# A change to a kernel

A Trainium2 kernel in Tile for eight cores. Each change is traced through the code before it is run; then its result is given, and at the end why.

## The inputs

From the reference program:

~~~python
kernel_name = 'mk_adj_resnorm_d4_adj_r2_09accc'
~~~

The reference program's inputs, by name, type and shape, before any split over the cores:

~~~text
x: bfloat16 [16, 512, 128]
adj: bfloat16 [512, 512]
L0_gnn_node_vec1: bfloat16 [512, 10]
L0_gnn_node_vec2: bfloat16 [10, 512]
L0_gnn_W: bfloat16 [896, 128]
L0_gnn_b: bfloat16 [128]
L1_gnn_W1: bfloat16 [256, 128]
L1_gnn_b1: bfloat16 [256]
L1_gnn_g1: bfloat16 [256]
L1_gnn_be1: bfloat16 [256]
L1_gnn_W2: bfloat16 [128, 256]
L1_gnn_b2: bfloat16 [128]
L1_gnn_g2: bfloat16 [128]
L1_gnn_be2: bfloat16 [128]
L2_gnn_Wg0: bfloat16 [128, 128]
L2_gnn_bg0: bfloat16 [128]
L2_gnn_Wg1: bfloat16 [128, 128]
L2_gnn_bg1: bfloat16 [128]
L2_gnn_Wih: bfloat16 [4, 512, 128]
L2_gnn_Whh: bfloat16 [4, 512, 128]
L2_gnn_bih: bfloat16 [4, 512]
L2_gnn_bhh: bfloat16 [4, 512]
L3_gnn_alpha_train: bfloat16 [512]
L3_gnn_w: bfloat16 [128, 128]
L3_gnn_d: bfloat16 [128]
L3_gnn_fc_in_w: bfloat16 [128, 128]
L3_gnn_fc_in_b: bfloat16 [128]
~~~

## The kernel

This version passes the check below.

~~~python
import math
from contextlib import ExitStack
from concourse import mybir
BF = mybir.dt.bfloat16
F32 = mybir.dt.float32
I32 = mybir.dt.int32
ALU = mybir.AluOpType
ACTF = mybir.ActivationFunctionType
AX = mybir.AxisListType
def input_shard_spec():
    return {"x": (("core_a", "core_b", "hbm"), None, None)}
def kernel(tc, ins, outs):
    nc = tc.nc
    out = outs[0]
    GROUPS = [list(range(8))]
    DT = 1.0 / 8.0
    EPS = 1e-5
    S128 = math.sqrt(128.0)
    V, A, P, TE = nc.vector, nc.scalar, nc.gpsimd, nc.tensor
    mm = nc.tensor.matmul
    GATE = [2, 0, 1, 3]
    with ExitStack() as es:
        sb = es.enter_context(tc.sbuf_pool(name="sb", bufs=1))
        wk = es.enter_context(tc.sbuf_pool(name="wk", bufs=2))
        pp = es.enter_context(tc.psum_pool(name="pp", bufs=1))
        es.enter_context(tc.manual_schedule())
        cnt = [0]
        def T(shape, dt, name):
            return sb.tile(shape, dt, name=name)
        def PS(bank, shape=(128, 512), dt=F32):
            cnt[0] += 1
            return pp.tile(list(shape), dt, name="ps%d" % cnt[0], offset=2048 * bank)
        A_sb = T([128, 4, 512], BF, "A_sb")
        xr = T([128, 2, 4, 128], BF, "xr")
        nv1 = T([128, 4, 10], BF, "nv1")
        nv2 = T([10, 512], BF, "nv2")
        W0 = T([128, 7, 128], BF, "W0")
        W1n = T([128, 2, 128], BF, "W1n")
        W2n = T([128, 256], BF, "W2n")
        Wg0 = T([128, 128], BF, "Wg0")
        Wg1 = T([128, 128], BF, "Wg1")
        Wihn = T([128, 4, 4, 128], BF, "Wihn")
        Whhn = T([128, 3, 4, 128], BF, "Whhn")
        w3 = T([128, 128], BF, "w3")
        fc = T([128, 128], BF, "fc")
        alp = T([128, 4], BF, "alp")
        b8 = T([128, 4, 128], BF, "b8")
        cols = T([128, 12], BF, "cols")
        adjv = ins["adj"].rearrange("(p t) m -> p t m", t=4)
        nc.sync.dma_start(out=nv1[:], in_=ins["L0_gnn_node_vec1"].rearrange("(p t) k -> p t k", t=4))
        nc.scalar.dma_start(out=nv2[:], in_=ins["L0_gnn_node_vec2"][:, :])
        nc.sync.dma_start(out=A_sb[:, 0:2, :], in_=adjv[:, 0:2, :])
        nc.scalar.dma_start(out=A_sb[:, 2:4, :], in_=adjv[:, 2:4, :])
        nc.sync.dma_start(out=xr[:], in_=ins["x"].rearrange("b (p t) d -> p b t d", t=4))
        nc.scalar.dma_start(out=W0[:], in_=ins["L0_gnn_W"].rearrange("(k d) o -> d k o", d=128))
        A.preload_act_table_set("natural_log_exp_and_others")
        idn = T([128, 128], BF, "idn")
        ones = T([128, 128], BF, "ones")
        nones = T([128, 1], BF, "nones")
        E4 = T([128, 4, 512], BF, "E4")
        onesw = T([128, 512], BF, "onesw")
        V.memset(idn[:], 0.0)
        V.memset(onesw[:], 1.0)
        V.memset(ones[:], 1.0)
        V.memset(E4[:], 0.0)
        V.memset(nones[:], -1.0)
        V.memset(b8[:], 0.0)
        P.affine_select(out=idn[:], in_=idn[:], compare_op=ALU.not_equal, fill=1.0, base=0,
                        pattern=[[-1, 128]], channel_multiplier=1)
        Cm = T([128, 128], BF, "Cm")
        P.tensor_scalar(Cm[:], idn[:], -1.0 / 128.0, None, ALU.add)
        P.affine_select(out=E4[:], in_=E4[:], compare_op=ALU.not_equal, fill=1.0, base=0,
                        pattern=[[1, 4], [-1, 512]], channel_multiplier=4)
        def col(name, j, n=1):
            nc.sync.dma_start(out=cols[:, j:j + n], in_=ins[name][:].rearrange("(c p) -> p c", p=128))
        col("L0_gnn_b", 0)
        nc.sync.dma_start(out=W1n[:], in_=ins["L1_gnn_W1"].rearrange("(c p) d -> p c d", p=128))
        nc.sync.dma_start(out=W2n[:], in_=ins["L1_gnn_W2"][:, :])
        nc.sync.dma_start(out=w3[:], in_=ins["L3_gnn_w"][:, :])
        col("L3_gnn_d", 9)
        nc.sync.dma_start(out=fc[:], in_=ins["L3_gnn_fc_in_w"][:, :])
        col("L1_gnn_g1", 1, 2)
        col("L1_gnn_be1", 3, 2)
        nc.sync.dma_start(out=Wihn[:], in_=ins["L2_gnn_Wih"].rearrange("q (g m) h -> m q g h", g=4))
        col("L3_gnn_fc_in_b", 10)
        col("L1_gnn_g2", 5)
        col("L1_gnn_be2", 6)
        nc.sync.dma_start(out=alp[:], in_=ins["L3_gnn_alpha_train"].rearrange("(p t) -> p t", t=4))
        nc.sync.dma_start(out=Wg0[:], in_=ins["L2_gnn_Wg0"][:, :])
        nc.sync.dma_start(out=Wg1[:], in_=ins["L2_gnn_Wg1"][:, :])
        col("L2_gnn_bg0", 7)
        col("L2_gnn_bg1", 8)
        nc.sync.dma_start(out=b8[0:4], in_=ins["L2_gnn_bih"].rearrange("q (g m) -> g q m", g=4))
        nc.sync.dma_start(out=b8[4:8], in_=ins["L2_gnn_bhh"].rearrange("q (g m) -> g q m", g=4))
        nc.sync.dma_start(out=Whhn[:], in_=ins["L2_gnn_Whh"][1:4].rearrange("q (g m) h -> m q g h", g=4))
        b0c, g1c, be1c, g2c, be2c = cols[:, 0:1], cols[:, 1:3], cols[:, 3:5], cols[:, 5:6], cols[:, 6:7]
        bg0c, bg1c, d3c, fcbc = cols[:, 7:8], cols[:, 8:9], cols[:, 9:10], cols[:, 10:11]
        def bc(ap, n=128):
            return ap.to_broadcast([128, n])
        def rep4(ap, k=4):
            return ap.unsqueeze(1).to_broadcast([ap.shape[0], k, 128])
        def rb(ap):
            return ap.unsqueeze(2).to_broadcast([128, ap.shape[1], 128])
        WihT = T([128, 4, 4, 128], BF, "WihT")
        WhhT = T([128, 3, 4, 128], BF, "WhhT")
        idf = T([128, 128], F32, "idf")
        wTf = T([128, 2, 128], F32, "wTf")
        dcl = T([128, 1], F32, "dcl")
        idc = T([128, 128], F32, "idc")
        M1 = T([128, 128], F32, "M1")
        M2 = T([128, 128], F32, "M2")
        M4 = T([128, 128], F32, "M4")
        Q = T([128, 9, 128], F32, "Q")
        fcf = T([128, 128], F32, "fcf")
        fcbf = T([128, 1], F32, "fcbf")
        ImM = T([128, 128], F32, "ImM")
        S = T([128, 8, 128], F32, "S")
        Fb = T([128, 9, 128], F32, "Fb")
        G = T([128, 9, 128], BF, "G")
        bin9 = T([128, 9], F32, "bin9")
        bef = T([128, 9, 128], F32, "bef")
        bet = T([128, 9, 128], BF, "bet")
        ind = T([128, 4, 256], BF, "ind")
        icol = T([128, 4], BF, "icol")
        Dg0 = T([128, 128], BF, "Dg0")
        ale = T([128, 4], F32, "ale")
        alcb = T([128, 4], BF, "alcb")
        PT = T([128, 4, 512], BF, "PT")
        tmpP = T([128, 4, 512], BF, "tmpP")
        CB = [float(math.comb(8, a)) for a in range(9)]
        def f_tr(W, D, q, bank, eng):
            p = PS(bank, (128, 4, 128), BF)
            for s in range(4):
                TE.transpose(p[:, s, :], W[:, q, GATE[s], :], idn[:])
            eng(out=D[:, q], in_=p[:])
        def f_c0():
            P.tensor_copy(out=idf[:], in_=idn[:])
            P.tensor_scalar(idc[:], idf[:], 1.0 - DT, None, ALU.mult)
            P.tensor_scalar(Q[:, 0, :], idf[:], -1.0 / 128.0, None, ALU.add)
            P.tensor_scalar(S[:, 7, :], Q[:, 0, :], DT, None, ALU.mult)
            for a in range(9):
                P.memset(bin9[:, a:a + 1], CB[a])
        def f_m2():
            p = PS(2, (128, 128))
            mm(p[:], lhsT=wTf[:, 1, :], rhs=wTf[:, 0, :], start=True, stop=True)
            V.scalar_tensor_tensor(out=M1[:], in0=p[:], scalar=DT, in1=idc[:], op0=ALU.mult, op1=ALU.add)
        def f_a():
            p = PS(3, (128, 2, 128))
            mm(p[:, 0, :], lhsT=M1[:], rhs=Q[:, 0, :], start=True, stop=True, skip_group_check=True)
            mm(p[:, 1, :], lhsT=M1[:], rhs=M1[:], start=True, stop=True, skip_group_check=True)
            A.copy(out=Q[:, 1, :], in_=p[:, 0, :])
            A.copy(out=M2[:], in_=p[:, 1, :])
        def f_b():
            p = PS(0, (128, 3, 128))
            mm(p[:, 0:2, :], lhsT=M2[:], rhs=Q[:, 0:2, :], start=True, stop=True, skip_group_check=True)
            mm(p[:, 2, :], lhsT=M2[:], rhs=M2[:], start=True, stop=True, skip_group_check=True)
            A.copy(out=Q[:, 2:4, :], in_=p[:, 0:2, :])
            A.copy(out=M4[:], in_=p[:, 2, :])
        def f_c():
            p = PS(1, (128, 4, 128))
            mm(p[:], lhsT=M4[:], rhs=Q[:, 0:4, :], start=True, stop=True)
            return lambda: A.copy(out=Q[:, 4:8, :], in_=p[:])
        def f_d():
            p = PS(6, (128, 128))
            mm(p[:], lhsT=M4[:], rhs=Q[:, 4, :], start=True, stop=True)
            V.tensor_copy(out=Q[:, 8, :], in_=p[:])
        def f_S(a, bank):
            p = PS(bank, (128, 128))
            mm(p[:], lhsT=ImM[:], rhs=S[:, a, :], start=True, stop=True)
            V.scalar_tensor_tensor(out=S[:, a - 1, :], in0=Q[:, 8 - a, :], scalar=DT * CB[a], in1=p[:],
                                   op0=ALU.mult, op1=ALU.add)
            if a == 1:
                P.tensor_add(out=S[:, 0, :], in0=S[:, 0, :], in1=Q[:, 0, :])
        def f_F(i, bank):
            p = PS(bank, (128, 3, 128))
            mm(p[:], lhsT=fcf[:], rhs=Q[:, 3 * i:3 * i + 3, :], start=True, stop=True)
            return lambda eng: eng(out=Fb[:, 3 * i:3 * i + 3, :], in_=p[:])
        def f_G(a):
            if a == 8:
                P.tensor_copy(out=G[:, 8, :], in_=Fb[:, 0, :])
            else:
                P.tensor_scalar(Fb[:, 8 - a, :], Fb[:, 8 - a, :], CB[a], None, ALU.mult)
                P.tensor_add(out=G[:, a, :], in0=Fb[:, 8 - a, :], in1=S[:, a, :])
        betc = T([128, 9], BF, "betc")
        def f_B0(bank):
            p = PS(bank, (128, 9))
            for k in range(9):
                mm(p[:, k:k + 1], lhsT=Q[:, k, :], rhs=fcbf[:], start=True, stop=True, skip_group_check=True)
            V.tensor_mul(out=betc[:], in0=p[:], in1=bin9[:])
        def f_B(i, bank, eng):
            p = PS(bank, (128, 3, 128))
            for j in range(3):
                mm(p[:, j, :], lhsT=bc(betc[:, 3 * i + j:3 * i + j + 1]), rhs=idn[:], start=True, stop=True,
                   skip_group_check=True)
            eng(out=bet[:, 3 * i:3 * i + 3, :], in_=p[:])
        def f_al():
            V.tensor_scalar(ale[:], ale[:], 1.0, None, ALU.add)
            V.reciprocal(ale[:], ale[:])
            V.tensor_scalar(alcb[:], ale[:], 0.5 * DT, None, ALU.mult)
        def f_ind():
            P.tensor_add(out=icol[:], in0=idn[:, 0:4], in1=idn[:, 4:8])
            for s in range(4):
                P.tensor_copy(out=ind[:, s, :], in_=bc(icol[:, GATE[s]:GATE[s] + 1], 256))
            P.tensor_mul(out=Dg0[:], in0=idn[:], in1=bc(bg0c))
        def f_PT(u):
            P.tensor_sub(out=tmpP[:, u, :], in0=AT[:, u, :], in1=E4[:, u, :])
            P.tensor_mul(out=PT[:, u, :], in0=tmpP[:, u, :], in1=al_bc[:])
        def warm(bank, n, w=512):
            p = PS(bank)
            for _ in range(n):
                mm(p[:, 0:w], lhsT=onesw[:, 0:128], rhs=onesw[:, 0:w], start=True, stop=True)
        f_c0()
        warm(7, 5, 384)
        nv1T = T([10, 4, 128], BF, "nv1T")
        p = PS(0, (128, 4, 128), BF)
        for t in range(4):
            TE.transpose(p[0:10, t, :], nv1[:, t, :], idn[:])
        V.tensor_copy(out=nv1T[:], in_=p[0:10])
        warm(7, 3, 256)
        mx = T([128, 4], F32, "mx")
        nmx = T([128, 4], F32, "nmx")
        ssum = T([128, 4], F32, "ssum")
        zs = []
        for t in range(4):
            p = PS(1 + t)
            mm(p[:], lhsT=nv1T[:, t, :], rhs=nv2[:], start=True, stop=True)
            z = T([128, 512], F32, "z%d" % t)
            V.tensor_scalar(z[:], p[:], 0.0, 0.0, ALU.max, ALU.max, accum_out=mx[:, t:t + 1])
            V.tensor_scalar(nmx[:, t:t + 1], mx[:, t:t + 1], -1.0, None, ALU.mult)
            zs.append(z)
        def expo(t):
            e = wk.tile([128, 512], BF, name="e")
            A.activation(e[:], zs[t][:], ACTF.Exp, bias=nmx[:, t:t + 1], accum_out=ssum[:, t:t + 1])
        AT = T([128, 4, 512], BF, "AT")
        pA = [PS(b, (128, 4, 128), BF) for b in (5, 6, 7, 0)]
        for t in range(4):
            for u in range(4):
                TE.transpose(pA[u][:, t, :], A_sb[:, t, u::4], idn[:])
        def evA(eng, u):
            eng(out=AT[:, u, :].rearrange("q (p t) -> q t p", t=4), in_=pA[u][:])
        expo(0)
        expo(1)
        evA(A.copy, 0)
        expo(2)
        evA(A.copy, 1)
        expo(3)
        evA(V.tensor_copy, 2)
        evA(V.tensor_copy, 3)
        xT = T([128, 2, 512], BF, "xT")
        p = PS(1, (128, 2, 4, 128), BF)
        for b in range(2):
            for t in range(4):
                TE.transpose(p[:, b, t, :], xr[:, b, t, :], idn[:])
        A.copy(out=xT[:, 0, :].rearrange("q (p t) -> q t p", t=4), in_=p[:, 0])
        pxT = p
        def bcast(cl, name, bank, eng):
            p = PS(bank)
            for t in range(4):
                mm(p[:], lhsT=bc(cl[:, t:t + 1]), rhs=E4[:, t, :], start=(t == 0), stop=(t == 3))
            r = T([128, 512], BF, name)
            eng(out=r[:], in_=p[:])
            return r
        wt = T([128, 5, 128], F32, "wt")
        P.tensor_add(out=wt[:, 0, :], in0=W0[:, 0, :], in1=idn[:])
        P.tensor_add(out=wt[:, 1:3, :], in0=W0[:, 1:3, :], in1=W0[:, 3:5, :])
        P.tensor_copy(out=wt[:, 3:5, :], in_=W0[:, 5:7, :])
        dj = T([128, 4, 128], BF, "dj")
        for t in range(4):
            P.tensor_mul(out=dj[:, t, :], in0=A_sb[:, t, t::4], in1=idn[:])
        P.tensor_scalar(dcl[:], d3c, 0.0, 1.0, ALU.max, ALU.min)
        wm = T([128, 5], F32, "wm")
        V.tensor_reduce(out=wm[:], in_=wt[:], op=ALU.add, axis=AX.X)
        V.tensor_scalar(wm[:], wm[:], -1.0 / 128.0, None, ALU.mult)
        Wc = T([128, 5, 128], BF, "Wc")
        P.tensor_tensor(out=Wc[:], in0=wt[:], in1=rb(wm[:]), op=ALU.add)
        AE = T([128, 4, 512], BF, "AE")
        for u in range(3):
            P.tensor_add(out=AE[:, u, :], in0=AT[:, u, :], in1=E4[:, u, :])
        rs = T([128, 4], F32, "rs")
        V.reciprocal(rs[:], ssum[:])
        a4 = T([128, 4], BF, "a4")
        V.tensor_mul(out=a4[:], in0=ssum[:], in1=rs[:])
        V.tensor_copy(out=xT[:, 1, :].rearrange("q (p t) -> q t p", t=4), in_=pxT[:, 1])
        s_bc = T([128, 512], BF, "s_bc")
        p = PS(2)
        for u in range(4):
            mm(p[:], lhsT=ones[:], rhs=AT[:, u, :], start=(u == 0), stop=(u == 3))
        A.copy(out=s_bc[:], in_=p[:])
        pd = PS(4, (128, 4))
        for t in range(4):
            for u in range(4):
                mm(pd[:, t:t + 1], lhsT=AT[:, u, t::4], rhs=ones[:, 0:1], start=(u == 0), stop=False)
            for u in range(4):
                mm(pd[:, t:t + 1], lhsT=A_sb[:, u, t::4], rhs=ones[:, 0:1], start=False, stop=False)
            mm(pd[:, t:t + 1], lhsT=dj[:, t, :], rhs=nones[:], start=False, stop=True)
        a_bc = bcast(a4, "a_bc", 3, A.copy)
        p_m1 = PS(1, (128, 128), BF)
        TE.transpose(p_m1[:], w3[:], idn[:])
        lnd = T([128, 4], F32, "lnd")
        dinv = T([128, 4], F32, "dinv")
        dinvb = T([128, 4], BF, "dinvb")
        A.activation(lnd[:], pd[:], ACTF.Ln, bias=1.0)
        A.activation(dinvb[:], lnd[:], ACTF.Exp, scale=-0.5)
        A.activation(dinv[:], lnd[:], ACTF.Exp, scale=-0.5)
        A.copy(out=wTf[:, 0, :], in_=p_m1[:])
        A.mul(wTf[:, 1, :], p_m1[:], dcl[:, 0:1])
        scl = T([128, 4, 2, 512], BF, "scl")
        for b in range(2):
            V.tensor_mul(out=scl[:, 0, b], in0=xT[:, b], in1=s_bc[:])
            V.tensor_mul(out=scl[:, 1, b], in0=scl[:, 0, b], in1=s_bc[:])
        for b in range(2):
            V.tensor_mul(out=scl[:, 2, b], in0=xT[:, b], in1=a_bc[:])
            V.tensor_mul(out=scl[:, 3, b], in0=scl[:, 2, b], in1=a_bc[:])
            if b == 0:
                V.tensor_add(out=AE[:, 3, :], in0=AT[:, 3, :], in1=E4[:, 3, :])
        x1 = T([128, 2, 4, 128], BF, "x1")
        x1d = T([128, 2, 4, 128], BF, "x1d")
        pl0 = [PS(5, (128, 4, 128)), PS(6, (128, 4, 128))]
        for b in range(2):
            mm(pl0[b][:], lhsT=bc(b0c), rhs=rep4(Cm[:]), start=True, stop=False, skip_group_check=True)
        def l0mm(b, ks):
            for k in ks:
                for t in range(4):
                    src = xT[:, b, t::4] if k == 0 else scl[:, k - 1, b, t::4]
                    mm(pl0[b][:, t, :], lhsT=src, rhs=Wc[:, k, :], start=False, stop=(t == 3 and k == 4),
                       skip_group_check=True)
        l0mm(0, (0,))
        l0mm(1, (0,))
        di_bc = bcast(dinvb, "di_bc", 7, A.copy)
        l0mm(0, (1, 2, 3, 4))
        l0mm(1, (1, 2, 3, 4))
        AH = T([128, 4, 512], BF, "AH")
        for u in (2, 3):
            P.tensor_mul(out=AH[:, u, :], in0=AE[:, u, :], in1=di_bc[:])
        V.tensor_mul(out=AH[:, 0:2, :], in0=AE[:, 0:2, :], in1=di_bc[:].unsqueeze(1).to_broadcast([128, 2, 512]))
        f_m2()
        P.tensor_sub(out=ImM[:], in0=idf[:], in1=M1[:])
        P.tensor_copy(out=fcf[:], in_=fc[:])
        P.tensor_copy(out=fcbf[:], in_=fcbc)
        f_ind()
        W12T = T([128, 4, 128], BF, "W12T")
        p = PS(0, (128, 4, 128), BF)
        for j, s in enumerate([W1n[:, 0, :], W1n[:, 1, :], W2n[:, 0:128], W2n[:, 128:256]]):
            TE.transpose(p[:, j, :], s, idn[:])
        pW12 = p
        def sumsq(p, n, eng, name):
            if eng is A:
                ss = T([128, n], F32, "ss" + name)
                for t in range(n):
                    j2 = wk.tile([128, 128], BF, name="j2a")
                    A.activation(j2[:], p[:, t, :], ACTF.Square, accum_out=ss[:, t:t + 1])
                return ss[:], 1.0 / 128.0
            st = T([128, n, 6], F32, "st" + name)
            mv = T([128, n, 2], F32, "mv" + name)
            for t in range(n):
                V.bn_stats(out=st[:, t, :], in_=p[:, t, :])
            for t in range(n):
                V.bn_aggr(out=mv[:, t, :], in_=st[:, t, :])
            return mv[:, :, 1], 1.0
        def rstd_act(r, ss, scale, n, name):
            l = wk.tile([128, n], F32, name="ln" + name)
            A.activation(l[:], ss, ACTF.Ln, scale=scale, bias=EPS)
            A.activation(r, l[:], ACTF.Exp, scale=-0.5)
        r0 = [T([128, 4], F32, "rl0_%d" % b) for b in range(2)]
        rd0 = [T([128, 4], F32, "rdl0_%d" % b) for b in range(2)]
        ss = [sumsq(pl0[0], 4, A, "l0"), sumsq(pl0[1], 4, V, "l0")]
        for b in range(2):
            rstd_act(r0[b][:], *ss[b], 4, "l0%d" % b)
            V.tensor_mul(out=rd0[b][:], in0=r0[b][:], in1=dinv[:])
            V.tensor_tensor(out=x1d[:, b], in0=pl0[b][:], in1=rb(rd0[b][:]), op=ALU.mult)
        A.copy(out=W12T[:], in_=pW12[:])
        f_a()
        warm(1, 4)
        snd1 = T([128, 2, 3], F32, "snd1")
        snd2 = T([128, 1, 3], F32, "snd2")
        P.memset(snd1[:], 1.0)
        P.memset(snd2[:], 1.0)
        agT = T([128, 2, 512], BF, "agT")
        pag = [PS(7), PS(0)]
        h1p = {}
        st1 = T([128, 2, 2, 6], F32, "st1")
        def agg1(b, us):
            for u in us:
                mm(pag[b][:], lhsT=x1d[:, b, u, :], rhs=AH[:, u, :], start=(u == 0), stop=(u == 3))
        def w1mm(b):
            for c in range(2):
                p = PS(3 + 2 * b + c)
                mm(p[:], lhsT=W12T[:, c, :], rhs=agT[:, b, :], start=True, stop=True)
                V.bn_stats(out=st1[:, c, b, :], in_=p[:])
                h1p[b, c] = p
        for b in range(2):
            V.tensor_tensor(out=x1[:, b], in0=pl0[b][:], in1=rb(r0[b][:]), op=ALU.mult)
        agg1(0, range(4))
        A.copy(out=agT[:, 0, :], in_=pag[0][:])
        agg1(1, range(3))
        w1mm(0)
        agg1(1, (3,))
        A.copy(out=agT[:, 1, :], in_=pag[1][:])
        A.activation(ale[:], alp[:], ACTF.Exp, scale=-1.0)
        w1mm(1)
        for c in range(2):
            V.bn_aggr(out=snd1[:, c, 1:3], in_=st1[:, c, :, :])
        def send(snd, n, name):
            rcv = T([128, 8, n, 3], F32, name)
            with tc.collective(replica_groups=GROUPS, shared_outs=[rcv[:]], sems=1) as cc:
                inc = cc.remote_dma_broadcast_einops(rcv[:].rearrange("p r c k -> p r (c k)"),
                                                     snd[:].rearrange("p c k -> p (c k)"),
                                                     remote_sem=cc.sems[0], repeat="R p f -> S p R f")
                cc.wait_inc(cc.sems[0], inc, acquire=[rcv[:]])
            return rcv
        def bn_scale(rcv, n, gam, bet, name):
            mv = T([128, n, 2], F32, name + "mv")
            for c in range(n):
                V.bn_aggr(out=mv[:, c, :], in_=rcv[:, :, c, :])
            rstd = T([128, n], F32, name + "r")
            l = T([128, n], F32, name + "l")
            A.activation(l[:], mv[:, :, 1], ACTF.Ln, bias=EPS)
            A.activation(rstd[:], l[:], ACTF.Exp, scale=-0.5)
            sc = T([128, n], F32, name + "sc")
            nsc = T([128, n], F32, name + "nsc")
            sh = T([128, n], F32, name + "sh")
            V.scalar_tensor_tensor(out=nsc[:], in0=rstd[:], scalar=-1.0, in1=gam, op0=ALU.mult, op1=ALU.mult)
            V.tensor_mul(out=sc[:], in0=rstd[:], in1=gam)
            for c in range(n):
                V.scalar_tensor_tensor(out=sh[:, c:c + 1], in0=mv[:, c, 0:1], scalar=nsc[:, c:c + 1],
                                       in1=bet[:, c:c + 1], op0=ALU.mult, op1=ALU.add)
            return sc, sh
        rcv1 = send(snd1, 2, "rcv1")
        f_tr(Wihn, WihT, 0, 1, A.copy)
        f_tr(Wihn, WihT, 1, 2, A.copy)
        f_b()
        f_tr(Wihn, WihT, 2, 7, V.tensor_copy)
        warm(1, 2)
        f_al()
        sc1, sh1 = bn_scale(rcv1, 2, g1c, be1c, "e1")
        oT = T([128, 2, 512], BF, "oT")
        st2 = T([128, 2, 6], F32, "st2")
        hh = T([128, 2, 2, 512], BF, "hh")
        hl = T([128, 2, 512], BF, "hl")
        fc_ev = f_c()
        po = [PS(7), PS(0)]
        for b in range(2):
            A.activation(hh[:, b, 0, :], h1p[b, 0][:], ACTF.Relu, bias=sh1[:, 0:1], scale=sc1[:, 0:1])
            V.tensor_scalar(hl[:, b, :], h1p[b, 1][:], sc1[:, 1:2], sh1[:, 1:2], ALU.mult, ALU.add)
            V.tensor_scalar(hh[:, b, 1, :], hl[:, b, :], 0.0, None, ALU.max)
            for c in range(2):
                mm(po[b][:], lhsT=W12T[:, 2 + c, :], rhs=hh[:, b, c, :], start=(c == 0), stop=(c == 1))
        fc_ev()
        for b in range(2):
            V.bn_stats(out=st2[:, b, :], in_=po[b][:])
            A.copy(out=oT[:, b, :], in_=po[b][:])
        V.bn_aggr(out=snd2[:, 0, 1:3], in_=st2[:])
        rcv2 = send(snd2, 1, "rcv2")
        px2 = [PS(3, (128, 4, 128)), PS(4, (128, 4, 128))]
        for b in range(2):
            mm(px2[b][:], lhsT=idn[:], rhs=x1[:, b], start=True, stop=False, skip_group_check=True)
        f_tr(Whhn, WhhT, 0, 5, V.tensor_copy)
        f_d()
        ev0 = f_F(0, 1)
        ev1 = f_F(1, 2)
        warm(5, 2)
        sc2, sh2 = bn_scale(rcv2, 1, g2c, be2c, "e2")
        ev0(A.copy)
        ev1(A.copy)
        SC = T([128, 128], BF, "SC")
        DC = T([128, 128], BF, "DC")
        V.tensor_scalar(SC[:], Cm[:], sc2[:, 0:1], None, ALU.mult)
        V.tensor_scalar(DC[:], Cm[:], sh2[:, 0:1], None, ALU.mult)
        x2 = T([128, 2, 4, 128], BF, "x2")
        for b in range(2):
            for t in range(4):
                mm(px2[b][:, t, :], lhsT=oT[:, b, t::4], rhs=SC[:], start=False, stop=False, skip_group_check=True)
            mm(px2[b][:], lhsT=ones[:], rhs=rep4(DC[:]), start=False, stop=True, skip_group_check=True)
        rx = [T([128, 4], F32, "rx2_%d" % b) for b in range(2)]
        al_bc = bcast(alcb, "al_bc", 0, V.tensor_copy)
        ev2 = f_F(2, 1)
        warm(2, 1)
        ssx = [sumsq(px2[0], 4, A, "x2"), sumsq(px2[1], 4, V, "x2")]
        for b in range(2):
            rstd_act(rx[b][:], *ssx[b], 4, "x2%d" % b)
            V.tensor_tensor(out=x2[:, b], in0=px2[b][:], in1=rb(rx[b][:]), op=ALU.mult)
        ev2(A.copy)
        hT = T([128, 2, 512], BF, "hT")
        ag = T([128, 2, 512], BF, "ag")
        h1 = T([128, 2, 512], BF, "h1")
        gr = T([128, 2, 4, 128], BF, "gr")
        pa = [PS(7), PS(2)]
        for b in range(2):
            for u in range(4):
                mm(pa[b][:], lhsT=x2[:, b, u, :], rhs=AT[:, u, :], start=(u == 0), stop=(u == 3))
            (A.copy if b == 0 else V.tensor_copy)(out=ag[:, b, :], in_=pa[b][:])
        pb = [PS(5), PS(6)]
        for b in range(2):
            mm(pb[b][:], lhsT=Dg0[:], rhs=s_bc[:], start=True, stop=False)
            mm(pb[b][:], lhsT=Wg0[:], rhs=ag[:, b, :], start=False, stop=True)
            A.activation(h1[:, b, :], pb[b][:], ACTF.Relu)
        pc = [PS(3, (128, 4, 128)), PS(4, (128, 4, 128))]
        for b in range(2):
            mm(pc[b][:], lhsT=bc(bg1c), rhs=rep4(idn[:]), start=True, stop=False, skip_group_check=True)
            for t in range(4):
                mm(pc[b][:, t, :], lhsT=h1[:, b, t::4], rhs=Wg1[:], start=False, stop=(t == 3), skip_group_check=True)
            (A.copy if b == 0 else V.tensor_copy)(out=gr[:, b], in_=pc[b][:])
        A.preload_act_table_set("sigmoid_and_others")
        pe = [PS(0), PS(1)]
        for b in range(2):
            for u in range(4):
                mm(pe[b][:], lhsT=gr[:, b, u, :], rhs=AT[:, u, :], start=(u == 0), stop=(u == 3))
            if b == 0:
                A.activation(hT[:, b, :], pe[b][:], ACTF.Relu)
            else:
                V.tensor_scalar(hT[:, b, :], pe[b][:], 0.0, None, ALU.max)
        HB = T([128, 2, 512], BF, "HB")
        units = []
        for b in range(2):
            us = []
            for half in range(2):
                sl = slice(256 * half, 256 * half + 256)
                us.append(dict(q=0, k=0, n=256, x=hT[:, b, sl], dst=HB[:, b, sl], last=True))
            for q, n, e in ((1, 256, 512), (2, 170, 510), (3, 128, 512)):
                for k in range(q + 1):
                    us.append(dict(q=q, k=k, n=n, x=HB[:, b, k:e:q + 1], dst=HB[:, b, q:e:q + 1], last=(k == q)))
            units.append(us)
        NU = len(units[0])
        def pre(b, i):
            if i >= NU:
                return
            u = units[b][i]
            n, q, k = u["n"], u["q"], u["k"]
            if q == 0:
                g = PS(2 * ((2 * i + b) % 3), (128, 4, 256))
            elif q < 3:
                g = PS(2 * (2 * b + i % 2), (128, 4, 256))
            else:
                g = PS(2 * b + i % 2, (128, 4, 128))
            u["g"] = g
            s = 3 if k == 0 else 2
            for lo, hi in ((0, 4),) if q == 3 else ((0, 2), (s, 4)):
                mm(g[:, lo:hi, 0:n], lhsT=b8[:, q, :], rhs=ind[:, lo:hi, 0:n], start=True, stop=False,
                   skip_group_check=True)
            if k > 0:
                for j in range(4):
                    mm(g[:, j, 0:n], lhsT=WihT[:, q, j, :], rhs=u["x"], start=False, stop=False, skip_group_check=True)
        def rec(b, i):
            u = units[b][i]
            g, n, q, k = u["g"], u["n"], u["q"], u["k"]
            for j in ((0, 1, 2, 3) if k else (0, 1, 3)):
                if k:
                    mm(g[:, j, 0:n], lhsT=WhhT[:, q - 1, j, :], rhs=units[b][i - 1]["h"], start=False,
                       stop=True, skip_group_check=True)
                else:
                    mm(g[:, j, 0:n], lhsT=WihT[:, q, j, :], rhs=u["x"], start=False, stop=True, skip_group_check=True)
        def gates(b, i):
            u = units[b][i]
            g, n, k = u["g"], u["n"], u["k"]
            gt = wk.tile([128, 256], BF, name="gt%d" % b)
            sg = wk.tile([128, 3, 256], BF, name="sg%d" % b)
            u["sg"] = sg
            A.activation(gt[:, 0:n], g[:, 0, 0:n], ACTF.Tanh)
            e = 3 if k else 2
            A.activation(sg[:, 0:e - 1, 0:n], g[:, 1:e, 0:n], ACTF.Sigmoid)
            c = wk.tile([128, 256], BF, name="c%d" % b)
            u["c"] = c
            if k:
                fcv = wk.tile([128, 256], BF, name="fc%d" % b)
                V.tensor_mul(out=c[:, 0:n], in0=sg[:, 0, 0:n], in1=gt[:, 0:n])
                V.tensor_mul(out=fcv[:, 0:n], in0=sg[:, 1, 0:n], in1=units[b][i - 1]["c"][:, 0:n])
                V.tensor_add(out=c[:, 0:n], in0=c[:, 0:n], in1=fcv[:, 0:n])
            else:
                V.tensor_mul(out=c[:, 0:n], in0=sg[:, 0, 0:n], in1=gt[:, 0:n])
        def outp(b, i, part=None):
            u = units[b][i]
            g, n = u["g"], u["n"]
            sg = u["sg"]
            if part != 1:
                A.activation(sg[:, 2, 0:n], g[:, 3, 0:n], ACTF.Sigmoid)
            if part == 0:
                return
            tcn = wk.tile([128, 256], BF, name="tc%d" % b)
            A.activation(tcn[:, 0:n], u["c"][:, 0:n], ACTF.Tanh)
            if u["last"]:
                V.tensor_mul(out=u["dst"], in0=sg[:, 2, 0:n], in1=tcn[:, 0:n])
            else:
                h = wk.tile([128, 256], BF, name="h%d" % b)
                V.tensor_mul(out=h[:, 0:n], in0=sg[:, 2, 0:n], in1=tcn[:, 0:n])
                u["h"] = h[:, 0:n]
        x3 = T([128, 2, 4, 128], BF, "x3")
        x3T = T([128, 2, 4, 128], BF, "x3T")
        mh = T([128, 8], F32, "mh")
        P.memset(mh[:], -0.5)
        st3 = T([128, 2, 4, 6], F32, "st3")
        mv3 = T([128, 2, 4, 2], F32, "mv3")
        ve3 = T([128, 2, 4], F32, "ve3")
        r3 = T([128, 2, 4], F32, "r3")
        p3 = {}
        def l_mm(b, ts, bank):
            p3[b, ts] = PS(bank, (128, len(ts), 128))
            for i, t in enumerate(ts):
                p = p3[b, ts][:, i, :]
                mm(p, lhsT=idn[:], rhs=x2[:, b, t, :], start=(i == 0), stop=False, skip_group_check=True)
                mm(p, lhsT=HB[:, b, t::4], rhs=Cm[:], start=False, stop=(i == len(ts) - 1), skip_group_check=True)
        def l_st(b, ts, t):
            V.bn_stats(out=st3[:, b, t, :], in_=p3[b, ts][:, t - ts[0], :])
        def l_ag(b, t):
            V.bn_aggr(out=mv3[:, b, t, :], in_=st3[:, b, t, :])
        def l_no(b, ts, t):
            V.tensor_scalar(x3[:, b, t, :], p3[b, ts][:, t - ts[0], :], r3[:, b, t:t + 1], None, ALU.mult)
        def l_tr(b, ts, bank, eng):
            p = PS(bank, (128, len(ts), 128), BF)
            for i, t in enumerate(ts):
                TE.transpose(p[:, i, :], x3[:, b, t, :], idn[:])
            eng(out=x3T[:, b, ts[0]:ts[-1] + 1, :], in_=p[:])
        T012, T3 = (0, 1, 2), (3,)
        VC = V.tensor_copy
        def fl(i, pos):
            if pos == 0:
                if i == 6:
                    f_B0(4)
                elif i == 7:
                    l_mm(0, T012, 6)
                    l_mm(1, T012, 7)
                    f_S(7, 4)
                elif i == 8:
                    f_S(5, 4)
                    l_st(1, T012, 0)
                elif i == 9:
                    f_S(3, 4)
                    f_B(1, 5, VC)
                elif i == 10:
                    f_S(1, 4)
                    l_no(0, T012, 2)
                    l_no(1, T012, 0)
            else:
                if i == 7:
                    for t in T012:
                        l_st(0, T012, t)
                    f_S(6, 5)
                elif i == 8:
                    l_st(1, T012, 1)
                    l_st(1, T012, 2)
                    for b in range(2):
                        for t in T012:
                            l_ag(b, t)
                    P.tensor_scalar(ve3[:, :, 0:3], mv3[:, :, 0:3, 1], EPS, None, ALU.add)
                    P.tensor_tensor(out=r3[:, :, 0:3], in0=ve3[:, :, 0:3],
                                    in1=mh[:, 0:6].rearrange("p (b t) -> p b t", b=2), op=ALU.pow)
                    f_S(4, 5)
                    f_B(0, 5, VC)
                elif i == 9:
                    f_S(2, 5)
                    l_no(0, T012, 0)
                    l_no(0, T012, 1)
        for u in range(4):
            f_PT(u)
        order = [(0, 0), (0, 1), (1, 0), (1, 1)]
        for b, i in order[:3]:
            pre(b, i)
            rec(b, i)
        f_tr(Wihn, WihT, 3, 6, VC)
        f_tr(Whhn, WhhT, 1, 7, VC)
        for j, (b, i) in enumerate(order):
            gates(b, i)
            outp(b, i, part=0)
            if j == 0:
                pre(1, 1)
                rec(1, 1)
                f_tr(Whhn, WhhT, 2, 6, VC)
            if j > 0:
                outp(*order[j - 1], part=1)
            if j == 2:
                pre(0, 2)
            if j == 3:
                rec(0, 2)
        outp(1, 1, part=1)
        pre(1, 2)
        for i in range(2, NU):
            if i > 2:
                rec(0, i)
            gates(0, i)
            rec(1, i)
            gates(1, i)
            pre(0, i + 1)
            pre(1, i + 1)
            fl(i, 0)
            outp(0, i)
            outp(1, i)
            fl(i, 1)
        for a in range(8, -1, -1):
            f_G(a)
        A.preload_act_table_set("natural_log_exp_and_others")
        l_tr(0, T012, 6, VC)
        l_mm(0, T3, 4)
        l_mm(1, T3, 5)
        warm(3, 3)
        l_st(0, T3, 3)
        l_st(1, T3, 3)
        l_ag(0, 3)
        l_ag(1, 3)
        l_no(1, T012, 1)
        l_no(1, T012, 2)
        A.activation(ve3[:, :, 3], mv3[:, :, 3, 1], ACTF.Ln, bias=EPS)
        A.activation(r3[:, :, 3], ve3[:, :, 3], ACTF.Exp, scale=-0.5)
        l_no(0, T3, 3)
        l_no(1, T3, 3)
        l_tr(1, T012, 7, A.copy)
        l_tr(0, T3, 6, A.copy)
        l_tr(1, T3, 7, A.copy)
        f_B(2, 5, VC)
        fin = T([128, 2, 4, 128], BF, "fin")
        every = T([128, 8, 2, 4, 128], BF, "every")
        outv = out.rearrange("(r b) (p t) d -> b p r t d", b=2, t=4)
        for b in range(2):
            Zp = None
            for a in range(8, -1, -1):
                base = 4 * b + 2 * (a % 2)
                ps = [PS(base + h, (128, 2, 128)) for h in range(2)]
                def tl(t):
                    return ps[t // 2][:, t % 2, :]
                for t in range(4):
                    mm(tl(t), lhsT=x3T[:, b, t, :], rhs=G[:, a, :], start=(t % 2 == 0), stop=(a == 8),
                       skip_group_check=True)
                if a < 8:
                    order = [(u, t) for u in (0, 1) for t in range(3)]
                    order += [(u, t) for u in (2, 3) for t in range(2)]
                    order += [(u, 2) for u in (2, 3)] + [(u, 3) for u in range(4)]
                    for u, t in order:
                        mm(tl(t), lhsT=PT[:, u, t::4], rhs=Zp[:, u, :], start=False, stop=(u == 3),
                           skip_group_check=True)
                Z = wk.tile([128, 4, 128], BF if a > 0 else F32, name="Z%d" % (a > 0))
                for h in range(2):
                    V.tensor_tensor(out=Z[:, 2 * h:2 * h + 2, :], in0=ps[h][:], in1=rep4(bet[:, 8 - a, :], 2), op=ALU.add)
                Zp = Z
            sf = T([128, 4], F32, "sf%d" % b)
            rf = T([128, 4], F32, "rf%d" % b)
            for t in range(4):
                j2 = wk.tile([128, 128], BF, name="j3%d" % (t % 2))
                if t < 2:
                    A.activation(j2[:], Zp[:, t, :], ACTF.Square, accum_out=sf[:, t:t + 1])
                else:
                    V.scalar_tensor_tensor(out=j2[:], in0=Zp[:, t, :], scalar=1.0, in1=Zp[:, t, :], op0=ALU.mult,
                                           op1=ALU.mult, accum_out=sf[:, t:t + 1])
            rstd_act(rf[:], sf[:], 1.0 / 128.0, 4, "f")
            for t in range(4):
                if t < 2:
                    V.tensor_scalar(fin[:, b, t, :], Zp[:, t, :], rf[:, t:t + 1], None, ALU.mult)
                else:
                    A.mul(fin[:, b, t, :], Zp[:, t, :], rf[:, t:t + 1])
            with tc.collective(replica_groups=GROUPS, shared_outs=[every[:, :, b]], sems=1) as cc:
                inc = cc.remote_dma_broadcast_einops(every[:, :, b].rearrange("p r t d -> p r (t d)"),
                                                     fin[:, b].rearrange("p t d -> p (t d)"),
                                                     remote_sem=cc.sems[0], repeat="R p f -> S p R f")
                cc.wait_inc(cc.sems[0], inc, acquire=[every[:, :, b]])
            for hf in range(2):
                rr = slice(4 * hf, 4 * hf + 4)
                (nc.sync if hf == 0 or b == 0 else nc.scalar).dma_start(out=outv[b][:, rr], in_=every[:, rr, b])
~~~

## The check

Each version is built for the chip and then run in the instruction-level simulator with its race detector on. The run must end, and the outputs must be finite and agree with the reference within bounds. A version can fail by a data race, a semaphore race, a deadlock, NaN or inf, wrong values, a read of memory that it has not written, or a refusal by the build. The simulator fills memory that was never written with NaN and refuses most reads of bytes that still belong to an earlier tile. Tile gives a tile its slot at its first write; tiles of one tag take their slots in the order in which the code first writes them, while other ready work may be reordered; a deadlock over slots is found when the kernel is built. The race detector takes semaphore waits and drains, with what follows from them, as order. Queue order serves between TensorE's matmuls and transposes, except in the row-tile case below; on another engine it does not order a compute instruction's write after an earlier compute instruction's read, whatever the distance. It also counts as data races, when nothing orders them, two engines on one PSUM bank and 32-partition quadrant, reads included; two matmuls from different row tiles of one tiling mode into one bank and quadrant; and two Pool instructions in which different Q7 cores both read or both write the same 16 partitions, the cores being counted from each operand's start partition. A wait on an engine's compute instruction covers its earlier compute instructions. Most reads of SBUF or PSUM bytes last written under another tensor's name are refused, padding included.

## Change 1, to the kernel above

~~~diff
--- before.py
+++ after.py
@@ -132,7 +132,7 @@
             p = PS(bank, (128, 4, 128), BF)
             for s in range(4):
                 TE.transpose(p[:, s, :], W[:, q, GATE[s], :], idn[:])
-            eng(out=D[:, q], in_=p[:])
+            return lambda e=eng: e(out=D[:, q], in_=p[:])
         def f_c0():
             P.tensor_copy(out=idf[:], in_=idn[:])
             P.tensor_scalar(idc[:], idf[:], 1.0 - DT, None, ALU.mult)
@@ -157,7 +157,7 @@
             A.copy(out=Q[:, 2:4, :], in_=p[:, 0:2, :])
             A.copy(out=M4[:], in_=p[:, 2, :])
         def f_c():
-            p = PS(1, (128, 4, 128))
+            p = PS(2, (128, 4, 128))
             mm(p[:], lhsT=M4[:], rhs=Q[:, 0:4, :], start=True, stop=True)
             return lambda: A.copy(out=Q[:, 4:8, :], in_=p[:])
         def f_d():
@@ -167,10 +167,12 @@
         def f_S(a, bank):
             p = PS(bank, (128, 128))
             mm(p[:], lhsT=ImM[:], rhs=S[:, a, :], start=True, stop=True)
-            V.scalar_tensor_tensor(out=S[:, a - 1, :], in0=Q[:, 8 - a, :], scalar=DT * CB[a], in1=p[:],
-                                   op0=ALU.mult, op1=ALU.add)
-            if a == 1:
-                P.tensor_add(out=S[:, 0, :], in0=S[:, 0, :], in1=Q[:, 0, :])
+            def ev():
+                V.scalar_tensor_tensor(out=S[:, a - 1, :], in0=Q[:, 8 - a, :], scalar=DT * CB[a], in1=p[:],
+                                       op0=ALU.mult, op1=ALU.add)
+                if a == 1:
+                    P.tensor_add(out=S[:, 0, :], in0=S[:, 0, :], in1=Q[:, 0, :])
+            return ev
         def f_F(i, bank):
             p = PS(bank, (128, 3, 128))
             mm(p[:], lhsT=fcf[:], rhs=Q[:, 3 * i:3 * i + 3, :], start=True, stop=True)
@@ -182,11 +184,12 @@
                 P.tensor_scalar(Fb[:, 8 - a, :], Fb[:, 8 - a, :], CB[a], None, ALU.mult)
                 P.tensor_add(out=G[:, a, :], in0=Fb[:, 8 - a, :], in1=S[:, a, :])
         betc = T([128, 9], BF, "betc")
+        Qb = T([128, 9, 128], BF, "Qb")
         def f_B0(bank):
             p = PS(bank, (128, 9))
             for k in range(9):
-                mm(p[:, k:k + 1], lhsT=Q[:, k, :], rhs=fcbf[:], start=True, stop=True, skip_group_check=True)
-            V.tensor_mul(out=betc[:], in0=p[:], in1=bin9[:])
+                mm(p[:, k:k + 1], lhsT=Qb[:, k, :], rhs=fcbc, start=True, stop=True, skip_group_check=True)
+            return lambda: V.tensor_mul(out=betc[:], in0=p[:], in1=bin9[:])
         def f_B(i, bank, eng):
             p = PS(bank, (128, 3, 128))
             for j in range(3):
@@ -396,6 +399,7 @@
         w1mm(0)
         agg1(1, (3,))
         A.copy(out=agT[:, 1, :], in_=pag[1][:])
+        evS = f_S(7, 1)
         A.activation(ale[:], alp[:], ACTF.Exp, scale=-1.0)
         w1mm(1)
         for c in range(2):
@@ -408,10 +412,11 @@
                                                      remote_sem=cc.sems[0], repeat="R p f -> S p R f")
                 cc.wait_inc(cc.sems[0], inc, acquire=[rcv[:]])
             return rcv
-        def bn_scale(rcv, n, gam, bet, name):
+        def bn_scale(rcv, n, gam, bet, name, mid):
             mv = T([128, n, 2], F32, name + "mv")
             for c in range(n):
                 V.bn_aggr(out=mv[:, c, :], in_=rcv[:, :, c, :])
+            mid()
             rstd = T([128, n], F32, name + "r")
             l = T([128, n], F32, name + "l")
             A.activation(l[:], mv[:, :, 1], ACTF.Ln, bias=EPS)
@@ -426,18 +431,23 @@
                                        in1=bet[:, c:c + 1], op0=ALU.mult, op1=ALU.add)
             return sc, sh
         rcv1 = send(snd1, 2, "rcv1")
-        f_tr(Wihn, WihT, 0, 1, A.copy)
-        f_tr(Wihn, WihT, 1, 2, A.copy)
+        evS()
+        evt0 = f_tr(Wihn, WihT, 0, 1, A.copy)
+        evt1 = f_tr(Wihn, WihT, 1, 2, A.copy)
+        evt0()
         f_b()
-        f_tr(Wihn, WihT, 2, 7, V.tensor_copy)
-        warm(1, 2)
+        evt1()
+        evt = f_tr(Wihn, WihT, 2, 7, V.tensor_copy)
+        evt()
         f_al()
-        sc1, sh1 = bn_scale(rcv1, 2, g1c, be1c, "e1")
+        evS = f_S(6, 1)
+        warm(2, 2)
+        fc_ev = f_c()
+        sc1, sh1 = bn_scale(rcv1, 2, g1c, be1c, "e1", evS)
         oT = T([128, 2, 512], BF, "oT")
         st2 = T([128, 2, 6], F32, "st2")
         hh = T([128, 2, 2, 512], BF, "hh")
         hl = T([128, 2, 512], BF, "hl")
-        fc_ev = f_c()
         po = [PS(7), PS(0)]
         for b in range(2):
             A.activation(hh[:, b, 0, :], h1p[b, 0][:], ACTF.Relu, bias=sh1[:, 0:1], scale=sc1[:, 0:1])
@@ -446,26 +456,32 @@
             for c in range(2):
                 mm(po[b][:], lhsT=W12T[:, 2 + c, :], rhs=hh[:, b, c, :], start=(c == 0), stop=(c == 1))
         fc_ev()
+        evS = f_S(5, 1)
         for b in range(2):
             V.bn_stats(out=st2[:, b, :], in_=po[b][:])
             A.copy(out=oT[:, b, :], in_=po[b][:])
         V.bn_aggr(out=snd2[:, 0, 1:3], in_=st2[:])
         rcv2 = send(snd2, 1, "rcv2")
+        evS()
         px2 = [PS(3, (128, 4, 128)), PS(4, (128, 4, 128))]
         for b in range(2):
             mm(px2[b][:], lhsT=idn[:], rhs=x1[:, b], start=True, stop=False, skip_group_check=True)
-        f_tr(Whhn, WhhT, 0, 5, V.tensor_copy)
+        f_tr(Whhn, WhhT, 0, 5, V.tensor_copy)()
         f_d()
         ev0 = f_F(0, 1)
+        evS = f_S(4, 5)
         ev1 = f_F(1, 2)
-        warm(5, 2)
-        sc2, sh2 = bn_scale(rcv2, 1, g2c, be2c, "e2")
+        warm(6, 2)
+        sc2, sh2 = bn_scale(rcv2, 1, g2c, be2c, "e2", evS)
         ev0(A.copy)
         ev1(A.copy)
         SC = T([128, 128], BF, "SC")
         DC = T([128, 128], BF, "DC")
         V.tensor_scalar(SC[:], Cm[:], sc2[:, 0:1], None, ALU.mult)
         V.tensor_scalar(DC[:], Cm[:], sh2[:, 0:1], None, ALU.mult)
+        evS = f_S(3, 5)
+        evS()
+        P.tensor_copy(out=Qb[:], in_=Q[:])
         x2 = T([128, 2, 4, 128], BF, "x2")
         for b in range(2):
             for t in range(4):
@@ -473,18 +489,22 @@
             mm(px2[b][:], lhsT=ones[:], rhs=rep4(DC[:]), start=False, stop=True, skip_group_check=True)
         rx = [T([128, 4], F32, "rx2_%d" % b) for b in range(2)]
         al_bc = bcast(alcb, "al_bc", 0, V.tensor_copy)
+        evS = f_S(2, 5)
         ev2 = f_F(2, 1)
-        warm(2, 1)
+        evB0 = f_B0(2)
         ssx = [sumsq(px2[0], 4, A, "x2"), sumsq(px2[1], 4, V, "x2")]
         for b in range(2):
             rstd_act(rx[b][:], *ssx[b], 4, "x2%d" % b)
             V.tensor_tensor(out=x2[:, b], in0=px2[b][:], in1=rb(rx[b][:]), op=ALU.mult)
-        ev2(A.copy)
+            if b == 0:
+                ev2(A.copy)
+        evS()
+        evB0()
         hT = T([128, 2, 512], BF, "hT")
         ag = T([128, 2, 512], BF, "ag")
         h1 = T([128, 2, 512], BF, "h1")
         gr = T([128, 2, 4, 128], BF, "gr")
-        pa = [PS(7), PS(2)]
+        pa = [PS(7), PS(0)]
         for b in range(2):
             for u in range(4):
                 mm(pa[b][:], lhsT=x2[:, b, u, :], rhs=AT[:, u, :], start=(u == 0), stop=(u == 3))
@@ -494,6 +514,7 @@
             mm(pb[b][:], lhsT=Dg0[:], rhs=s_bc[:], start=True, stop=False)
             mm(pb[b][:], lhsT=Wg0[:], rhs=ag[:, b, :], start=False, stop=True)
             A.activation(h1[:, b, :], pb[b][:], ACTF.Relu)
+        f_S(1, 2)()
         pc = [PS(3, (128, 4, 128)), PS(4, (128, 4, 128))]
         for b in range(2):
             mm(pc[b][:], lhsT=bc(bg1c), rhs=rep4(idn[:]), start=True, stop=False, skip_group_check=True)
@@ -613,27 +634,19 @@
         VC = V.tensor_copy
         def fl(i, pos):
             if pos == 0:
-                if i == 6:
-                    f_B0(4)
-                elif i == 7:
+                if i == 7:
                     l_mm(0, T012, 6)
                     l_mm(1, T012, 7)
-                    f_S(7, 4)
                 elif i == 8:
-                    f_S(5, 4)
                     l_st(1, T012, 0)
-                elif i == 9:
-                    f_S(3, 4)
-                    f_B(1, 5, VC)
                 elif i == 10:
-                    f_S(1, 4)
                     l_no(0, T012, 2)
                     l_no(1, T012, 0)
             else:
                 if i == 7:
                     for t in T012:
                         l_st(0, T012, t)
-                    f_S(6, 5)
+                    f_B(0, 5, VC)
                 elif i == 8:
                     l_st(1, T012, 1)
                     l_st(1, T012, 2)
@@ -643,30 +656,35 @@
                     P.tensor_scalar(ve3[:, :, 0:3], mv3[:, :, 0:3, 1], EPS, None, ALU.add)
                     P.tensor_tensor(out=r3[:, :, 0:3], in0=ve3[:, :, 0:3],
                                     in1=mh[:, 0:6].rearrange("p (b t) -> p b t", b=2), op=ALU.pow)
-                    f_S(4, 5)
-                    f_B(0, 5, VC)
+                    f_B(1, 5, VC)
                 elif i == 9:
-                    f_S(2, 5)
                     l_no(0, T012, 0)
                     l_no(0, T012, 1)
         for u in range(4):
             f_PT(u)
+        for a in range(8, -1, -1):
+            f_G(a)
         order = [(0, 0), (0, 1), (1, 0), (1, 1)]
         for b, i in order[:3]:
             pre(b, i)
             rec(b, i)
-        f_tr(Wihn, WihT, 3, 6, VC)
-        f_tr(Whhn, WhhT, 1, 7, VC)
+        e1 = f_tr(Wihn, WihT, 3, 6, VC)
+        e2 = f_tr(Whhn, WhhT, 1, 7, VC)
         for j, (b, i) in enumerate(order):
             gates(b, i)
             outp(b, i, part=0)
             if j == 0:
+                e1()
                 pre(1, 1)
                 rec(1, 1)
-                f_tr(Whhn, WhhT, 2, 6, VC)
+                e3 = f_tr(Whhn, WhhT, 2, 6, VC)
+                warm(7, 5)
+            if j == 1:
+                e2()
             if j > 0:
                 outp(*order[j - 1], part=1)
             if j == 2:
+                e3()
                 pre(0, 2)
             if j == 3:
                 rec(0, 2)
@@ -684,8 +702,6 @@
             outp(0, i)
             outp(1, i)
             fl(i, 1)
-        for a in range(8, -1, -1):
-            f_G(a)
         A.preload_act_table_set("natural_log_exp_and_others")
         l_tr(0, T012, 6, VC)
         l_mm(0, T3, 4)
@@ -704,7 +720,6 @@
         l_tr(1, T012, 7, A.copy)
         l_tr(0, T3, 6, A.copy)
         l_tr(1, T3, 7, A.copy)
-        f_B(2, 5, VC)
         fin = T([128, 2, 4, 128], BF, "fin")
         every = T([128, 8, 2, 4, 128], BF, "every")
         outv = out.rearrange("(r b) (p t) d -> b p r t d", b=2, t=4)
~~~

### Trace

1. Hunks in order.
   - `f_tr` returns its evacuation as a closure.
   - `f_c` moves from bank 1 to bank 2.
   - `f_S` returns `ev`.
   - `Qb` (BF, [128,9,128], 2304 bytes) is added; `f_B0` takes `Qb` and `fcbc` and returns a closure.
   - `f_S(7,1)` is issued before `w1mm(1)`.
   - `bn_scale` gains `mid`.
   - Around the two sends, `f_tr`, `f_S(6,1)`, `f_c`, `f_S(5,1)`, `f_S(4,5)`, `f_S(3,5)` and the `Qb` copy are placed.
   - `f_S(2,5)` and `f_B0(2)` are placed, `pa` becomes banks 7 and 0, and `f_S(1,2)` follows `pb`.
   - `fl` loses `f_S` and `f_B0`; `f_B(0)` and `f_B(1)` come one trip earlier.
   - `f_G` moves before the recurrent loop.
   - `e1`, `e2`, `e3` split the transposes, and `warm(7, 5)` is added.
   - The final `f_B(2, 5, VC)` is removed.

2. Is the S recursion in order? `f_S(a)` reads `S[a]` and `Q[8-a]`, and writes `S[a-1]`.
   - a=7: `S[7]` comes from `f_c0`; `Q[1]` comes from `f_a`. Its `evS()` runs after the first send.
   - a=6: the matmul follows that, and `Q[2]` comes from `f_b`. Its ev is `mid` in "e1".
   - a=5: `S[5]` is written, and `Q[3]` comes from `f_b`.
   - a=4: `Q[4]` comes from `fc_ev()`, called earlier. Its ev is `mid` in "e2".
   - a=3, 2, 1 use `Q[5]`, `Q[6]`, `Q[7]`, all from `fc_ev`.
   - `S[0]` gets its `tensor_add` inside the a=1 ev.
   Each operand is written before its read.

3. Do banks 1 and 2 survive until the delayed evacuations?
   - Bank 1: `f_S(7,1)`, then `evS()`, then the `f_tr` q=0 tile, `evt0()`, `f_S(6,1)`, `mid`, `f_S(5,1)`, `evS()`, `f_F(0,1)`, `ev0`, `f_F(2,1)`, `ev2`, then `pe[1]`. Each tile is read before the next is written.
   - Bank 2: `f_tr` q=1, `evt1()`, `warm(2,2)`, `f_c`, `fc_ev()`, `f_F(1,2)`, `ev1`, `f_B0(2)`, `evB0()`, `f_S(1,2)` with its ev called at once. The lines are sequential, and Tile adds the waits between engines.

4. Banks 5, 6, 7 and 0 before the recurrent part. `f_tr(Whhn,...,0,5)` is evacuated at once, then `f_S(4,5)`, `mid`, `f_S(3,5)` with `evS()`, `f_S(2,5)` with `evS()`, then `pb[0]`. `warm(6,2)` follows `f_d`'s copy. `pa[1]` on bank 0 follows the copy of `al_bc`, and `pe[0]` on bank 0 follows the copy of `pa[1]` into `ag`. These close.

5. Is `Qb` legal and written? `P.tensor_copy(out=Qb[:], in_=Q[:])` is SBUF to SBUF on GpSimd, after `f_d` wrote `Q[8]`. `f_B0` then pairs bf16 `Qb[:, k, :]` with bf16 `fcbc`, 9 columns of one bank, each a closed single-matmul group. The space growth of 2304 bytes is small. This closes.

6. `f_G` moved early: it reads `Fb[0..8]` (from `ev0`, `ev1`, `ev2`) and `S[0..7]`. All are issued before it, and `G` is read only in the final loop. This closes too.

7. Bank 7 in the recurrent start. `e2 = f_tr(Whhn, WhhT, 1, 7, VC)` writes a tile at bank 7 and leaves its copy pending. Trip j=0: `gates(0,0)`, `e1()` reads bank 6, `pre(1,1)` uses `2 * ((2*1+1) % 3)` = 0, so banks 0 and 1; `e3` writes bank 6, and then `warm(7, 5)` makes a new tile with `offset=2048 * 7` and writes 512 fp32 columns, the whole bank. Only at j=1 does `if j == 1: e2()` read the earlier tile at bank 7. Does anything call `e2()` before the warm? No line does. Before the change the copy sat inside `f_tr`, ahead of everything. So, in code order, the transposes of `Whhn` are overwritten by `onesw` products before `WhhT[:, 1]` is copied. The read meets bytes last written under another tensor's name.

8. Could the overlap instead make the warm wait for release of the earlier tile? That release would follow `e2()`, which the code issues later. A scheduler holding to code order would then see a slot cycle at build; one holding only per-engine order would delay the warm past `e2()`, since the Vector work before `e2()` (`gates(0,1)`) needs only `rec(0,1)`, already issued. So this site alone leaves more than one form of failure.

9. `fl` after the change. i=7, pos 1: `f_B(0, 5, VC)` uses bank 5. Unit (1,6) has q=2 and held banks 4 and 5, with its last read in `outp(1,6)` in the previous trip. Units with i≥7 have q=3 and use banks 0 to 3. i=8: `f_B(1, 5, VC)`. `betc` was written by `evB0()` long before. No conflict here.

10. Who writes `bet[:, 6:9, :]` now? `f_B(i)` writes `bet[:, 3*i:3*i+3, :]`: i=0 gives 0–2, i=1 gives 3–5. The only `f_B(2, ...)` call stood after `l_tr(1, T3, 7, A.copy)` and is removed; no added line contains it. No memset covers `bet`, and `bef` is another tensor. In the final loop, `rep4(bet[:, 8 - a, :], 2)` reads index 0 at a=8, index 5 at a=3, index 6 at a=2, and 8 at a=0. So from a=2, b=0 the Vector add reads SBUF bytes that nothing has written, on every schedule. The simulator holds NaN there, and it would pass through `Z` to `fin`.

11. Weighing. Two independent faults stand: the bank 7 tile read after `warm(7, 5)` took its bytes, and the unwritten `bet[:, 6:9]`. The second is certain whatever the scheduler does. Both are most directly reads of bytes that do not hold the named tile's data. A build-time slot cycle at bank 7, or a report of NaN downstream of `bet`, remains possible as the form seen first. The forecast is a failing run by a read of unwritten or foreign memory.

Verdict before the run: it reads memory that it has not written, or goes out of bounds (chance of passing: 2 in 100).

### Result

The version read memory that it had not written, or went out of bounds.

~~~text
concourse.bass_interp.WorkerFailure: Worker process crashed during simulation: 1 (exit code 1), 2 (exit code 1), 3 (exit code 1), 4 (exit code 1), 5 (exit code 1), 6 (exit code 1), 7 (exit code 1), 8 (exit code 1)
Worker 1 raised RuntimeError: Attempt to read data for sbuf tensor bet_185 (id: 45) accessed memory that's uninitialized
(The other workers' errors are in this exception's `raised`, and on stderr.)
~~~

## Trying a fix

Step 10 found this fault. The message's `bet_185` is `bet`, whose blocks 6 to 8 lost their only writer with the removed `f_B(2, 5, VC)`. A repair needs that call before the final loop; trip 9 continues the two that the change moved into trips 7 and 8.

~~~diff
--- before.py
+++ after.py
@@ -659,4 +659,5 @@
                     f_B(1, 5, VC)
                 elif i == 9:
+                    f_B(2, 5, VC)
                     l_no(0, T012, 0)
                     l_no(0, T012, 1)
~~~

The three calls fill `bet` 0 to 8. In trip 9 the recurrent tiles use banks 0 to 3 and `l_mm` holds 6 and 7, so bank 5 is free once `f_B(1, 5, VC)` is copied; no space is added. For bank 7, `warm(7, 5)` waits for the copy in `e2()`, whose inputs are issued earlier, so no cycle arises. What remains is a late race report, or the bf16 rounding of `Qb` exceeding the bounds. Chance of passing: 88 in 100.

The patched version passed the check.

The run confirms that the added call supplies the missing blocks and that the other hunks, `warm(7, 5)` and the bf16 `Qb` included, pass beside it; the patched version was not run on a chip. The patch cures the fault and gives up no part of the change. The printed code shows another place: after `l_tr(1, T3, 7, A.copy)`, where bank 5 is free again once `l_no(1, T3, 3)` has read it. No run tested that place together with the other hunks of the change. The try's "A repair needs that call before the final loop" is stricter than the rule: the blocks have only to be written ahead of the first add that reads them, the one at a=2 for b=0.

## Why change 1 failed

For most reads, a tensor's bytes must be written before they are read, whatever the order of the engines. That rule comes from the check, which refused the read; the missing writer comes from the code. Before the change, the `f_B(2, ...)` call that stood just ahead of the final loop supplied these blocks. A chip would add whatever bytes lay there in place of the bias (not run): real harm.

The trace in hindsight. The forecast was right, and step 10 decided it. Its NaN path was not reached, because the read itself was refused.

False steps:
- Step 7: "the transposes of `Whhn` are overwritten by `onesw` products before `WhhT[:, 1]` is copied", and the read "meets bytes last written under another tensor's name". The patched version keeps `warm(7, 5)` before `e2()` and passes. Of overlapping tiles placed by offset, Tile keeps the first writes in program order and makes each wait for the last use of the earlier tile, here the copy in `e2()`.
- Step 8: "this site alone leaves more than one form of failure". The site does not fail. The build raised no slot cycle, and the step's other branch, the warm delayed past `e2()`, is the one that holds.
- Step 11: "Two independent faults stand". There is one.

To carry over. When a change moves one-time setup calls between schedule slots, list the index range each call writes and check that the remaining calls still cover every index the consumer loop reads; here `f_B` needed i=0, 1 and 2.
